# A change to a kernel

A Trainium2 kernel in raw Bass. Each change is traced through the code before it is run; then its result is given, and at the end why.

## The inputs

From the reference program:

~~~python
kernel_name = 'mk_gnn_resnorm_d1_gnn_r8_697fc6'
~~~

The reference program's inputs, by name, type and shape:

~~~text
x: float32 [6250, 256]
src: int32 [100000]
dst: int32 [100000]
L0_gnn_Wq: float32 [256, 256]
L0_gnn_bq: float32 [256]
L0_gnn_Wk: float32 [256, 256]
L0_gnn_bk: float32 [256]
L0_gnn_Wv: float32 [256, 256]
L0_gnn_bv: float32 [256]
L0_gnn_Wp: float32 [256, 256]
L0_gnn_bp: float32 [256]
L0_gnn_ln_g: float32 [256]
L0_gnn_ln_b: float32 [256]
L0_gnn_W1: float32 [1024, 256]
L0_gnn_b1: float32 [1024]
L0_gnn_W2: float32 [256, 1024]
L0_gnn_b2: float32 [256]
~~~

## The kernel

This version passes the check below. Parts that the changes do not touch are left out, as marked.

~~~python
import concourse.bass as bass
from concourse import mybir
from contextlib import ExitStack
P = 128
C, H = 256, 8
HD = C // H
HIDDEN = 4 * C
KC = C // P
FC = HIDDEN // P
ACC = C + H
TILES = 4
SLOTS = 8
HALF_TURN = SLOTS // 2
HALF = 16
WIN = 32
WINDOW_STARTS = (0, 10, 25, 41)
PAIR_TILES = 2 * TILES
# ... lines 18 to 26 left out
SB = 2 * P
X_SLOTS = 5
ST_SLOTS = 4
# ... lines 30 to 47 stand in the diff
    Q_UNITS = EARLY_Q + TURNS - 1
    Q_CHECKED = (PAIRS - 2) // 4
    ROWS = UNITS * SB
    KV_HALVES = sum(kv_halves(u) for u in range(UNITS))
    SUPERBLOCKS = -(-nodes // SB)
    FIRST_ROWS = nodes - (SUPERBLOCKS - 1) * SB
    WINDOWS = -(-nodes // P)
    CHECKED = PAIRS // 4
# ... lines 56 to 63 stand in the diff
    kv_dram = nc.dram_tensor("kv_rows", [KV_HALVES * P, 2 * C], f32).ap()
    q_dram = nc.dram_tensor("q_rows", [Q_UNITS * SB, C], f32).ap()
    agg_dram = nc.dram_tensor("agg_rows", [ROWS, ACC], f32).ap()
    ctx, early = ExitStack(), ExitStack()
    with ctx:
        def sb(name, shape, dt=f32, stack=ctx):
            return stack.enter_context(nc.sbuf_tensor(name, shape, dt))
        def sem(name):
            return ctx.enter_context(nc.semaphore(name))
        iota_row = sb("iota_row", [P, P])
        iota_col = sb("iota_col", [P, 1])
# ... lines 75 to 109 stand in the diff
        onehotT = sb("onehotT", [P, 4, 2 * P])
# ... lines 111 to 117 stand in the diff
        acc_sb = sb("acc_sb", [P, 4, ACC])
        agg_in = sb("agg_in", [P, 2, ACC])
# ... lines 120 to 127 left out
        hT = sb("hT", [P, KC, SB])
# ... lines 129 to 133 left out
        root = sb("root", [P, 4, 6])
        window_base = sb("window_base", [P, 1])
# ... lines 136 to 142 stand in the diff
        xT_parts = sb("xT_parts", [P, 2, 2, KC, SB], f32r, early)
        kv_out = sb("kv_out", [P, ST_SLOTS, 2, 2 * C], f32, early)
# ... lines 145 to 150 stand in the diff
        bank6 = ctx.enter_context(nc.psum_tensor("bank6", [P, 512], f32))
        bank7 = ctx.enter_context(nc.psum_tensor("bank7", [P, 512], f32))
        s_const = sem("constants_ready")
        s_ident = sem("ident_cleared")
        s_placer = sem("place_rows_ready")
# ... lines 156 to 162 stand in the diff
        s_w2 = sem("ffn2_weights_in")
        s_whi = sem("qkv_weights_hi")
        s_wlo = sem("qkv_weights_lo")
        s_bias = sem("bias_parts")
        s_lo = sem("bias_lo_row_in")
# ... lines 168 to 171 left out
        s_mm = sem("kv_projected")
# ... lines 173 to 185 left out
        s_tstart = sem("tile_starts_ready")
        s_start = sem("window_starts_ready")
# ... lines 188 to 193 stand in the diff
        s_qe = sem("q_rows_ready")
        s_prod = sem("prod_ready")
# ... lines 196 to 198 left out
        s_ev = sem("weighted_ready")
# ... lines 200 to 223 left out
        f_ev = sem("ffn1_biased")
# ... lines 225 to 254 left out
        s_gate_sp = sem("gate_sp")
        block = ctx.enter_context(nc.Block())
        def weight_part(t):
            return (slice(t, t + 1), slice(C, 3 * C)) if t < KC else (slice(0, KC), slice(0, C))
# ... lines 259 to 273 stand in the diff
                return TILES
            return sum((n // 2 * PAIR_TILES + 2 * t + n % 2) * P < EDGES for t in range(TILES))
        def pairs_needed(s):
            return min(4 * s + 3, PAIRS) if isinstance(s, int) else 4 * s + 3
        def general_tiles(eng, window_start=None, group_start=None, tile=None, window_end=None):
            with eng.Fori(0, WINDOWS) as w:
# ... lines 280 to 292 left out
        def on_general(eng, path):
            eng.wait_ge(s_flag, 1)
# ... lines 295 to 297 left out
        def gather_rows(rows, index):
            return nc.gpsimd.indirect_dma_start(
                out=rows, out_offset=None, in_=kv_dram,
                in_offset=bass.IndirectOffsetOnAxis(ap=index, axis=0))
# ... lines 302 to 309 left out
        def wv_transposes(bank=bank6):
            for a in range(2):
                for k in range(KC):
                    last = nc.tensor.transpose(bank[:, (a * KC + k) * P:(a * KC + k + 1) * P],
# ... lines 314 to 317 left out
        def bias_matmul(rows, col):
            cols = slice(col, col + rows.shape[1])
            nc.tensor.matmul(rows, one_rows[:], bias_rows[:, cols], start=True, stop=False)
        def out_projection():
            bias_matmul(bank6[:], 0)
            for a in range(2):
                for k in range(KC):
                    last = nc.tensor.matmul(bank6[:, a * C:(a + 1) * C],
# ... lines 326 to 332 left out
        def h_transposes():
            for k in range(KC):
                for a in range(2):
                    last = nc.tensor.transpose(bank7[:, k * SB + a * P:k * SB + (a + 1) * P],
                                               hn[:, a, k * P:(k + 1) * P], ident[:])
            return last
        def scale_hT():
            for k in range(KC):
                last = nc.scalar.activation(hT[:, k], bank7[:, k * SB:(k + 1) * SB], ACT.Identity,
                                            scale=lngb_sb[:, k, 0:1], bias=lngb_sb[:, k, 1:2])
            return last
        def ffn1_pair(pair, bank=bank7):
            for j in range(2):
                f = 2 * pair + j
                for k in range(KC):
                    last = nc.tensor.matmul(bank[:, j * SB:(j + 1) * SB],
# ... lines 349 to 351 left out
        def bias_pair(pair, bank=bank7):
            for j in range(2):
                f = 2 * pair + j
                last = nc.scalar.activation(hid[:, f], bank[:, j * SB:(j + 1) * SB], ACT.Identity,
# ... lines 356 to 359 left out
        def ffn2_part(fs, bank=bank6):
            if fs[0] == 0:
                bias_matmul(bank[:], 2 * C)
            for f in fs:
                for a in range(2):
                    last = nc.tensor.matmul(bank[:, a * C:(a + 1) * C], hid[:, f, a * P:(a + 1) * P],
# ... lines 366 to 370 left out
        def moments(tiles, step):
            rows = [(i, x2[:, i] if i < 2 else z[:, i - 2]) for i in range(tiles.start, tiles.stop)]
            step(*[nc.vector.bn_stats(stats[:, i], v) for i, v in rows])
            nc.vector.sem_inc(s_gate_dve, 1)
# ... lines 375 to 386 left out
        def scale_rows(to, rows, first, tiles=range(2)):
            for a in tiles:
                last = nc.scalar.activation(to[:, a], rows[:, a], ACT.Identity, scale=root[:, first + a, 0:1],
                                            bias=root[:, first + a, 5:6])
            return last
        def norm_rows(to, rows, first):
            for a in range(2):
                last = nc.vector.tensor_scalar(to[:, a], rows[:, a], mv[:, first + a, 0:1],
# ... lines 395 to 411 left out
        def _(sp):
# ... lines 413 to 421 left out
            def load_destination_rows(turn, t):
                cols = bass.ds(turn * (SLOTS * P) + t * (HALF_TURN * P), HALF_TURN * P)
                sp.dma_start(dst_rows[:, t], edge_dstT[:, cols]).then_inc(s_drow[t], 16)
# ... lines 425 to 427 left out
            load_weight(KC)
            sp.dma_start(bkv_sb[:], b_kv.broadcast_to([P, 2 * C])).then_inc(s_bq, 16)
            sp.dma_start(bq_sb[:], b_q.broadcast_to([P, C])).then_inc(s_bq, 16)
            for u in range(1, min(X_SLOTS, UNITS)):
# ... lines 432 to 437 stand in the diff
                load_destination_rows(0, t)
            for u in range(UNITS):
# ... lines 440 to 443 left out
                if u < EARLY_Q:
                    sp.wait_ge(s_qb, u + 1)
                    sp.dma_start(q_dram[u * SB:(u + 1) * SB, :].rearrange("(a p) n -> p a n", p=P), q_out[:, u])\
# ... lines 447 to 455 stand in the diff
            sp.wait_ge(s_qst, 16 * EARLY_Q)
            def pair_base(p):
                sp.sem_inc(s_gate_sp, 1)
                return sp.value_load(bases_sb[0:1, bass.ds(p, 1)], min_val=0, max_val=NODES - 1)
            def load_q_windows(p, slot):
# ... lines 461 to 463 left out
                for i in range(TILES):
                    sp.dma_start(qwin[WIN * i:WIN * (i + 1), slot], q_dram[bass.ds(base + WINDOW_STARTS[i], WIN), :])\
                        .then_inc(s_qwin[slot], 16)
            def load_next_rows(turn, t):
                sp.wait_ge(s_ohT, 4 * turn + 2 * t + 2)
                sp.sem_inc(s_gate_sp, 1)
                load_destination_rows(turn + 1, t)
            def load_sources(turn, parity, t):
                for b in range(4):
                    sp.wait_ge(s_kv[4 * t + b], 64 * (turn + 1))
                sp.sem_inc(s_gate_sp, 1)
                buffer = 2 * parity + t
                sp.dma_start(src_sb[:, buffer], edge_src[:, bass.ds((2 * turn + (4 + t)) * HALF, HALF)])\
                    .then_inc(s_src[buffer], 16)
            def load_q_unit(turn):
                if exists(turn - 1, Q_UNITS - EARLY_Q):
                    sp.wait_ge(f_qm, turn)
                    sp.sem_inc(s_gate_sp, 1)
                sp.dma_start(xq_sb[:], xT[:, bass.ds((turn + EARLY_Q) * SB, SB)].rearrange("(k p) n -> p k n", p=P))\
                    .then_inc(f_xq, 16)
            def store_q_unit(turn):
                sp.wait_ge(f_qb, turn + 1)
                sp.sem_inc(s_gate_sp, 1)
                sp.dma_start(q_dram[bass.ds((turn + EARLY_Q) * SB, SB), :].rearrange("(a p) n -> p a n", p=P), q_next[:])\
                    .then_inc(f_qst, 16)
            def store_sums(p, slot):
                base = pair_base(p)
                sp.wait_ge(s_accc, p + 1)
                if exists(p - 1, PAIRS):
                    sp.sem_inc(s_gate_sp, 1)
                    sp.wait_ge(s_aggst, 16 * p)
                sp.sem_inc(s_gate_sp, 1)
# ... lines 496 to 504 stand in the diff
                if (turn, i) in ((0, 7), (1, 1)):
                    k = turn
                    sp.dma_start(w1_sb[:, k * HIDDEN:(k + 1) * HIDDEN], w1T[k * P:(k + 1) * P, :]).then_inc(s_w1, 16)
                if (turn, i) in ((1, 3), (1, 5)):
                    fs = slice((i // 4) * FC // 2 * P, (i // 4 + 1) * FC // 2 * P)
                    sp.dma_start(w2_sb[:, (i // 4) * FC // 2 * C:(i // 4 + 1) * FC // 2 * C]
                                 .rearrange("p (k n) -> p k n", k=FC // 2),
                                 w2T[fs, :].rearrange("(k p) n -> p k n", p=P)).then_inc(s_w2, 16)
            def load_node_sums(s):
                sp.wait_ge(s_aggst, 16 * pairs_needed(s))
                if exists(s - 1, SUPERBLOCKS):
                    sp.sem_inc(s_gate_sp, 1)
                    sp.wait_ge(f_wv, s)
                sp.sem_inc(s_gate_sp, 1)
                load_sums(s).then_inc(f_agg, 16)
            def load_node_x(s):
                if exists(s - 1, SUPERBLOCKS):
                    sp.wait_ge(f_xx, s)
                sp.sem_inc(s_gate_sp, 1)
                load_x(s).then_inc(f_x, 16)
            def load_last_x(s):
                sp.wait_ge(f_x, 16 * s)
                sp.wait_ge(f_qst, 16 * (Q_UNITS - EARLY_Q))
                sp.sem_inc(s_gate_sp, 1)
                load_x(s, q_next).then_inc(f_x, 16)
            def store_nodes(s):
                sp.wait_ge(f_out, s + 1)
                if exists(s - 1, SUPERBLOCKS):
                    sp.sem_inc(s_gate_sp, 1)
                    sp.wait_ge(f_st, 16 * s)
                sp.sem_inc(s_gate_sp, 1)
# ... lines 536 to 571 left out
            last = SUPERBLOCKS - 1
# ... lines 573 to 575 left out
            for a in range(2):
                sp.wait_ge(f_out, SUPERBLOCKS + a)
                first = (last - 1) * SB + FIRST_ROWS + a * P
                sp.dma_start(out[first:first + P, :], y_out[:, a]).then_inc(f_st, 16)
            sp.wait_ge(f_st, 16 * (SUPERBLOCKS + 1))
            def general():
                sp.sem_inc(g_turn, 1)
                def window(w):
                    sp.wait_ge(g_turn, w * (HALVES * HALF) + 1)
                    sp.sem_inc(s_gate_sp, 1)
                    sp.dma_start(qwin[:, 0], q_dram[bass.ds(w * P, P), :]).then_inc(g_q, 16)
                def group(n, g):
                    sp.wait_ge(g_turn, n * HALF + 1)
                    sp.sem_inc(s_gate_sp, 1)
                    sp.dma_start(src_sb[:, 0], edge_src[:, bass.ds(g * HALF, HALF)]).then_inc(g_src, 16)
                    sp.dma_start(g_dst_sb[:], edge_dst[:, bass.ds(g * HALF, HALF)]).then_inc(g_dst, 16)
                def store(w):
                    sp.wait_ge(g_turn, (w + 1) * (HALVES * HALF) + 1)
                    sp.sem_inc(s_gate_sp, 1)
                    sp.dma_start(agg_dram[bass.ds(w * P, P), :], acc_sb[:, 0]).then_inc(g_st, 16)
                    sp.wait_ge(g_st, 16 * (w + 1))
                    sp.sem_inc(s_gate_sp, 1)
                general_tiles(sp, window_start=window, group_start=group, window_end=store)
                def nodes(s):
                    if exists(s - 1, SUPERBLOCKS):
                        sp.wait_ge(g_out, 16 * s)
                        sp.sem_inc(s_gate_sp, 1)
# ... lines 603 to 605 left out
                    sp.sem_inc(s_gate_sp, 1)
# ... lines 607 to 611 left out
        def _(pool):
            nc.gpsimd.memset(ident[:], 0.0).then_inc(s_ident, 1)
# ... lines 614 to 625 left out
            for i in range(TILES):
# ... lines 627 to 630 left out
            nc.gpsimd.memset(one_rows[:].bitcast(f32), 1.0).then_inc(s_const, 1)
            pool.wait_ge(s_ident, 1)
# ... lines 633 to 638 stand in the diff
            def edges(turn, r, parity):
                for i in range(SLOTS):
                    n = SLOTS * turn + i
# ... lines 642 to 644 left out
                    if i % 4 == 0:
                        pool.wait_ge(s_src[buffer], 16 * (r + 1))
# ... lines 647 to 653 stand in the diff
            def general():
                def group(n, g):
                    pool.wait_ge(g_src, 16 * (n + 1))
                def tile(m, n, i):
                    pool.wait_ge(g_turn, m + 1)
                    pool.sem_inc(s_gate_pool, 1)
                    gather_rows(kv[:, 0, 0, :], src_sb[:, 0, i:i + 1]).then_inc(g_kv[i], 16)
# ... lines 661 to 663 left out
        def _(pe):
            def split_matmul(rows, terms):
                passes = [(l[i], r[j]) for i, j in ((0, 0), (0, 1), (1, 0)) for l, r in terms]
                for n, (lhsT, rhs) in enumerate(passes):
                    last = nc.tensor.matmul(rows, lhsT, rhs, start=(n == 0), stop=(n == len(passes) - 1))
                return last
            def first_rows(rows):
# ... lines 671 to 680 left out
                for k in range(KC):
                    last = nc.tensor.matmul(rows, x_lo[k], w_hi[k], start=False, stop=(k == KC - 1))
                return last
            for u in range(UNITS):
                if u:
                    pe.wait_ge(s_xlo, u + 1)
                for a in range(kv_halves(u)):
# ... lines 688 to 690 left out
                    if n == 0:
                        first_rows(quad[:, 0, :]).then_inc(s_mm, 1)
# ... lines 693 to 696 left out
                    ) for k in range(KC)]).then_inc(s_mm, 1)
# ... lines 698 to 701 left out
                if u == 0:
                    pe.wait_ge(s_whi, KC + 1)
                    pe.wait_ge(s_wlo, KC + 1)
                for a in range(2):
                    rows = (bank4, bank5)[u % 2][:, a * C:(a + 1) * C]
                    last = split_matmul(rows, [(
# ... lines 708 to 710 left out
                last.then_inc(s_qm, 1)
# ... lines 712 to 716 left out
            def q_rows(n, slot, p, uses):
                pe.wait_ge(s_qwin[slot // 2], 64 * uses)
                pe.wait_ge(s_ohT, p + 1)
# ... lines 720 to 722 left out
                for i in range(TILES):
                    rows = slice(WIN * i, WIN * (i + 1))
                    last = nc.tensor.matmul(quad[:, i, 0:C], onehotT[rows, slot // 2, cols], qwin[rows, slot // 2],
                                            start=True, stop=True)
                last.then_inc(s_qe, 1)
            def sums(n, slot, p):
                pe.wait_ge(s_ev, n + 1)
                if slot % 2 == 0 and exists(p - 1, PAIRS):
                    pe.wait_ge(s_accc, p)
                for i in range(TILES):
                    last = nc.tensor.matmul(bank4[WIN * i:WIN * (i + 1), 0:ACC],
                                            onehot[:, slot // 2, TILES * (slot % 2) + i, :], ev[:, slot % 4, i],
                                            start=(slot % 2 == 0 and (i > 0 or not exists(p - 1, PAIRS))),
                                            stop=(slot % 2 == 1), skip_group_check=(i == 0))
                last.then_inc(s_part, 1)
            def project_q(turn):
                pe.wait_ge(f_xq, 16 * (turn + 1))
                if exists(turn - 3, SUPERBLOCKS):
                    pe.wait_ge(f_z, turn - 2)
# ... lines 742 to 749 stand in the diff
                    pe.wait_ge(f_qb, s + 2)
                if exists(s - 2, SUPERBLOCKS):
                    pe.wait_ge(f_z, s - 1)
                wv_transposes().then_inc(f_wvT, 1)
            def project_out(s):
# ... lines 755 to 762 stand in the diff
                if exists(s - 1, SUPERBLOCKS):
                    pe.wait_ge(f_ev, 4 * s)
                h_transposes().then_inc(f_hTp, 1)
            def ffn1(s, pair):
                pe.wait_ge(f_hT, s + 1)
                if pair == 0 and isinstance(s, int) and s == 0:
                    pe.wait_ge(s_w1, 32)
                if pair > 0:
                    pe.wait_ge(f_ev, 4 * s + pair)
                ffn1_pair(pair).then_inc(f_f1, 1)
            def ffn2(s, part):
# ... lines 774 to 781 left out
                last = ffn2_part(F2_PARTS[part])
                if part == 2:
                    last.then_inc(f_f2, 1)
            def edges(turn, r, parity):
                for i in range(SLOTS):
# ... lines 787 to 793 left out
                    if exists(n - 2, BATCHES):
                        sums(n - 2, (i - 2) % SLOTS, 4 * turn + (i - 2) // 2)
# ... lines 796 to 800 left out
            def node_steps(turn, i):
# ... lines 802 to 807 stand in the diff
                    transpose_wv(turn - 1)
# ... lines 809 to 816 left out
            pe.wait_ge(s_kvb, KV_HALVES)
            pe.wait_ge(s_qb, EARLY_Q)
            pe.wait_ge(s_chk, 8)
# ... lines 820 to 826 stand in the diff
            pe.wait_ge(f_gelu, s - 1)
# ... lines 828 to 848 left out
            pe.wait_ge(s_ev, BATCHES)
# ... lines 850 to 859 left out
            def general():
                def tile(m, n, i):
                    pe.wait_ge(g_oh, m + 1)
                    nc.tensor.transpose(bank4[:, 0:P], g_onehot[:], ident[:]).then_inc(g_ohT, 1)
# ... lines 864 to 869 left out
                def window(w):
                    pe.wait_ge(g_q, 16 * (w + 1))
                    pe.sem_inc(s_gate_pe, 1)
# ... lines 873 to 890 left out
        def _(act):
            def x_high(u):
                act.wait_ge(s_x[u % X_SLOTS], 16 * (u // X_SLOTS + 1))
                if u >= 2:
                    act.wait_ge(s_mm, 2 * u - 2)
                    act.wait_ge(s_qm, min(u - 1, EARLY_Q))
                nc.scalar.activation(xT_parts[:, u % 2, 0], xT_sb[:, u % X_SLOTS], ACT.Copy).then_inc(s_xhi, 1)
            def weight_high(t):
                ks, cols = weight_part(t)
                act.wait_ge(s_w[t], 16)
                nc.scalar.activation(wqkv_sb[:, 0, ks, cols], wqkv_in[:, ks, cols], ACT.Copy).then_inc(s_whi, 1)
            weight_high(0)
            x_high(0)
            for t in range(1, KC + 1):
# ... lines 905 to 910 stand in the diff
                    act.wait_ge(s_ohT, p)
                nc.scalar.activation(distance[:], dst_rows[:, slot // 2, slot % 2 * 2 * P:(slot % 2 + 1) * 2 * P],
                                     ACT.Abs, bias=minus_start[:, bass.ds(p, 1)]).then_inc(s_dist, 1)
# ... lines 914 to 916 left out
                nc.scalar.activation(onehotT[:, slot], distance[:], ACT.Relu, scale=-1.0, bias=one_col[:])                    .then_inc(s_ohT, 1)
            def exponent(n, slot):
                act.wait_ge(s_clip, n + 1)
                if exists(n - 1, BATCHES):
                    act.wait_ge(s_ev, n)
                if exists(n - 4, BATCHES):
                    act.wait_ge(s_part, n - 3)
                first = EX_COL + slot % 2 * TILES * H
# ... lines 925 to 928 left out
            def stage(p, slot):
# ... lines 930 to 932 left out
                nc.scalar.activation(staged[:, slot % 2], bank4[:, 0:ACC], ACT.Copy).then_inc(s_stc, 1)
            def copy_sums(p, slot):
                act.wait_ge(s_mrg, p + 1)
                if exists(p - 4, PAIRS):
                    act.wait_ge(s_aggst, 16 * (p - 3))
# ... lines 938 to 946 stand in the diff
                    act.wait_ge(f_hTp, c)
# ... lines 948 to 963 left out
            def ffn1_bias(s, pair):
# ... lines 965 to 967 left out
                bias_pair(pair).then_inc(f_ev, 1)
            def gelu(s, fs=range(FC)):
                act.wait_ge(f_ev, 4 * s + 4)
# ... lines 971 to 973 left out
            def last_gelus(s):
                act.wait_ge(f_f2, s)
                for f in range(FC):
                    act.wait_ge(f_f1, 4 * s + f // 2 + 1)
                    nc.scalar.activation(hid[:, f], quad[:, (2, 3, 0, 1)[f // 2], f % 2 * SB:(f % 2 + 1) * SB],
# ... lines 979 to 986 stand in the diff
                    copy_wv(turn - 1)
# ... lines 988 to 1014 left out
            act.wait_ge(s_kvb, KV_HALVES)
            act.wait_ge(s_qb, EARLY_Q)
            act.wait_ge(s_const, 9)
            nc.scalar.activation(bank5[:, IOTA_COL:IOTA_COL + WIN], iota_row[:, 0:WIN], ACT.Copy).then_inc(s_iota, 1)
            act.wait_ge(s_start, 1)
            act.wait_ge(s_rise, 2)
# ... lines 1021 to 1026 stand in the diff
            act.wait_ge(f_y, s)
            copy_wvT(bank4).then_inc(f_wvTc, 1)
# ... lines 1029 to 1039 left out
            def general():
                def tile(m, n, i):
                    act.wait_ge(g_ohT, m + 1)
                    nc.scalar.activation(onehotT[:, 0, 0:P], bank4[:, 0:P], ACT.Copy).then_inc(g_ohTc, 1)
# ... lines 1044 to 1062 left out
        def _(dve):
            def x_low(u):
                dve.wait_ge(s_xhi, u + 1)
                nc.vector.tensor_tensor(xT_parts[:, u % 2, 1], xT_sb[:, u % X_SLOTS],
                                        xT_parts[:, u % 2, 0].bitcast(f32), ALU.subtract).then_inc(s_xlo, 1)
            def add_biases(u):
                for a in range(kv_halves(u)):
                    n = 2 * u + a
                    dve.wait_ge(s_mm, n + 1)
# ... lines 1072 to 1105 left out
            def check_step(k):
# ... lines 1107 to 1120 left out
                if k == 2:
                    nc.vector.tensor_scalar(minus_start[:], bases_sb[:, 0:PAIRS], place_row[:], -1.0,
                                            ALU.add, ALU.mult).then_inc(s_start, 1)
                    nc.vector.tensor_tensor(base_rise[:], bases_sb[:, 1:PAIRS + 1], bases_sb[:, 0:PAIRS],
                                            ALU.subtract).then_inc(s_rise, 1)
# ... lines 1126 to 1133 left out
                if k == 5:
                    nc.vector.tensor_tensor(by_pair(beyond[:]), over_tiles(bases_sb[:, 1:PAIRS + 1]),
                                            by_pair(dst_sb[:]), ALU.subtract)
                    nc.vector.memset(parts[:, 2], -float(NO_NODE)).then_inc(s_chk, 1)
# ... lines 1138 to 1161 left out
            def set_flag():
# ... lines 1163 to 1168 left out
                nc.vector.tensor_tensor(slack[:, PAIRS + CHECKED:PAIRS + CHECKED + Q_CHECKED], q_ends[:],
                                        bases_sb[0:1, 5:PAIRS:4], ALU.subtract).then_inc(s_chk, 1)
# ... lines 1171 to 1177 left out
            def weight_low(t):
                ks, cols = weight_part(t)
                dve.wait_ge(s_whi, t + 1)
                nc.vector.tensor_tensor(wqkv_sb[:, 1, ks, cols], wqkv_in[:, ks, cols],
                                        wqkv_sb[:, 0, ks, cols].bitcast(f32), ALU.subtract).then_inc(s_wlo, 1)
            weight_low(0)
            x_low(0)
            for t in range(1, KC + 1):
                weight_low(t)
            x_low(1)
            dve.wait_ge(s_bq, 32)
            for u in range(UNITS):
# ... lines 1190 to 1195 stand in the diff
            def onehots(p, slot):
                if exists(p - 1, PAIRS):
# ... lines 1198 to 1200 left out
                nc.vector.tensor_tensor(onehot[:, slot],
                                        dloc[:, bass.ds(p * PAIR_TILES, PAIR_TILES)].unsqueeze(2)
                                        .broadcast_to([P, PAIR_TILES, WIN]),
                                        bank5[:, IOTA_COL:IOTA_COL + WIN].unsqueeze(1)
                                        .broadcast_to([P, PAIR_TILES, WIN]),
                                        ALU.is_equal).then_inc(s_oh, 1)
            def products(n, slot, turn):
                dve.wait_ge(s_kv[slot], 64 * turn + 16 * gathered(n))
                dve.wait_ge(s_qe, n + 1)
                if exists(n - 2, BATCHES):
                    dve.wait_ge(s_score, n - 1)
                nc.vector.tensor_tensor(prod[:, slot % 2].rearrange("p (i c) -> p i c", c=C), kv[:, slot, :, 0:C],
                                        quad[:, :, 0:C], ALU.mult).then_inc(s_prod, 1)
            def scores(n, slot):
# ... lines 1215 to 1217 left out
                nc.vector.tensor_reduce(score[:, slot % 2], prod[:, slot % 2].rearrange("p (h d) -> p h d", d=HD),
# ... lines 1219 to 1225 left out
            def weight(n, slot):
                dve.wait_ge(s_exp, n + 1)
                first = EX_COL + slot % 2 * TILES * H
                nc.vector.tensor_tensor(ev[:, slot % 4, :, 0:C].rearrange("p i (h d) -> p i h d", d=HD),
# ... lines 1230 to 1232 left out
                                        ALU.mult).then_inc(s_ev, 1)
# ... lines 1234 to 1264 left out
            def output(s, bank=bank6):
                dve.wait_ge(f_f2, s + 1)
                dve.wait_ge(f_xx, s + 1)
# ... lines 1268 to 1277 stand in the diff
                def step(*instructions):
# ... lines 1279 to 1294 left out
            def node_steps(turn, i):
                if i == 1 and exists(turn - 2, SUPERBLOCKS):
                    residual_twice(turn - 2)
                if i == 2 and exists(turn, Q_UNITS - EARLY_Q):
# ... lines 1299 to 1306 stand in the diff
                if i == 6 and exists(turn - 1, SUPERBLOCKS):
                    norm_roots(turn - 1)
            def edges(turn, r, parity):
                for i in range(SLOTS):
                    n = SLOTS * turn + i
                    if exists(n - 1, BATCHES):
                        clip(n - 1, (i - 1) % SLOTS)
# ... lines 1314 to 1347 left out
            def general():
                dve.wait_ge(g_turn, 1)
                nc.vector.memset(window_base[:], -float(P)).then_inc(g_win, 1)
                def window(w):
# ... lines 1352 to 1359 left out
                    dve.sem_inc(s_gate_dve, 1)
                def group(n, g):
                    dve.wait_ge(g_dst, 16 * (n + 1))
                    nc.vector.tensor_tensor(g_dloc[:], g_dst_sb[:], window_base[:].broadcast_to([P, HALF]),
                                            ALU.subtract).then_inc(g_loc, 1)
                    dve.wait_ge(g_loc, n + 1)
                def tile(m, n, i):
# ... lines 1367 to 1387 left out
                    dve.sem_inc(s_gate_dve, 1)
                def stored(w):
                    dve.wait_ge(g_st, 16 * (w + 1))
                    dve.sem_inc(s_gate_dve, 1)
                general_tiles(dve, window_start=window, group_start=group, tile=tile, window_end=stored)
                def nodes(s):
# ... lines 1394 to 1415 left out
                    dve.sem_inc(s_gate_dve, 1)
                general_nodes(dve, nodes)
            on_general(dve, general)
def kernel(**inputs):
# ... lines 1420 to 1426 left out
    src = np.concatenate([a["src"], np.zeros(fill, a["src"].dtype)])
    dst = np.concatenate([a["dst"], np.full(fill, NO_NODE, a["dst"].dtype)])
    order = np.arange(EDGE_COLS).reshape(PAIRS, TILES, 2).transpose(0, 2, 1).reshape(-1)
    tiles_dst = dst.reshape(EDGE_COLS, P)[order]
    rows_dst = np.full((TURNS * SLOTS, TILES, P), NO_NODE, dst.dtype)
    rows_dst[:BATCHES] = tiles_dst.reshape(BATCHES, TILES, P)
    firsts = np.minimum(np.arange(PAIRS) * PAIR_TILES * P, EDGES - 1)
    bases = np.concatenate([np.zeros(1, dst.dtype), dst[firsts[1:]], np.full(1, NODES - 1, dst.dtype)])
# ... lines 1435 to 1445 stand in the diff
        "edge_src": np.concatenate([src.reshape(EDGE_COLS, P)[order].T, np.zeros((P, 4 * HALF), src.dtype)], axis=1),
        "edge_dst": tiles_dst.T,
        "edge_dstT": np.repeat(rows_dst.transpose(1, 0, 2).reshape(TILES, -1), WIN, axis=0),
# ... lines 1449 to 1459 left out
~~~

## The check

Each version is built for the chip and then run in the instruction-level simulator with its race detector on. The run must end, and the outputs must be finite and agree with the reference within bounds. A version can fail by a data race, a semaphore race, a deadlock, NaN or inf, wrong values, a read of memory that it has not written, or a refusal by the build. The simulator fills memory that was never written with NaN and refuses most reads of bytes that still belong to an earlier tile.

## Change 1, to the kernel above

~~~diff
--- before.py
+++ after.py
@@ -30,18 +30,24 @@
 EARLY_Q = 2
 CHECK_FROM = 3
 CHECK_STEPS = 13
+BIAS_SPLIT = (14, 16, 18)
+X_TILE = TILES - 1
+X_COPIED = {5: 3, 7: 6}
 EX_COL = 0
 IOTA_COL = 2 * TILES * H
 GENERAL_STEPS = 15 + FC + 2 * NORM_STEPS
 def configure(nodes, edges):
     global NODES, EDGES, BATCHES, PAIRS, TURNS, HALVES, EDGE_COLS, FULL_TILES, REST
     global UNITS, ROWS, SUPERBLOCKS, FIRST_ROWS, WINDOWS, CHECKED, Q_UNITS, Q_CHECKED, LAST_TILES
-    global KV_HALVES
+    global KV_HALVES, LOOPED, LOOP_FROM, X_TILES
     NODES, EDGES = nodes, edges
     HALVES = -(-edges // (P * HALF))
     BATCHES = HALVES * HALF // TILES
     PAIRS = BATCHES // 2
     TURNS = -(-(BATCHES + 3) // SLOTS)
+    LOOPED = max(TURNS - 7, 0) // 2
+    LOOP_FROM = 6 if LOOPED else TURNS - 1
+    X_TILES = [(turn, i) for turn in range(TURNS) for i in x_slots(turn)]
     EDGE_COLS = BATCHES * TILES
     FULL_TILES, REST = divmod(edges, P)
     UNITS = max(-(-(nodes + STORE_ROWS) // SB), EARLY_Q)
@@ -56,8 +62,14 @@
     LAST_TILES = FULL_TILES - (PAIRS - 1) * PAIR_TILES
 def kv_halves(u):
     return 1 if u * SB + P >= NODES else 2
+def x_slots(turn):
+    if not isinstance(turn, int) or LOOP_FROM <= turn < LOOP_FROM + 2 * LOOPED:
+        return (7,)
+    return (5, 7) if turn < 2 else ()
+def x_index(turn, i):
+    return X_TILES.index((turn, i)) if isinstance(turn, int) else turn + (X_TILES.index((LOOP_FROM, i)) - LOOP_FROM)
 configure(6250, 100000)
-def gnn_program(nc, xT, x, w_qkvT, b_kv, b_q, wpT, b_rows, ln_gb, w1T, b1, w2T, edge_src, edge_dst, edge_dstT,
+def gnn_program(nc, xT, x, x_src, w_qkvT, b_kv, b_q, wpT, b_rows, ln_gb, w1T, b1, w2T, edge_src, edge_dst, edge_dstT,
                 bases, out):
     f32, f32r, i32 = mybir.dt.float32, mybir.dt.float32r, mybir.dt.int32
     ALU, ACT, AX = mybir.AluOpType, mybir.ActivationFunctionType, mybir.AxisListType
@@ -75,35 +87,31 @@
         ident = sb("ident", [P, P])
         one_rows = sb("one_rows", [2, P], f32r)
         one_col = sb("one_col", [P, 1])
-        tile_start = sb("tile_start", [P, 2, TILES])
         place_row = sb("place_row", [P, 1])
         place = sb("place", [P, 2, P])
         minus_start = sb("minus_start", [P, PAIRS])
         node_ends = sb("node_ends", [1, CHECKED])
         q_ends = sb("q_ends", [1, Q_CHECKED])
-        wq_sb = sb("wq_sb", [P, KC * C])
+        wqkv_in = sb("wqkv_in", [P, KC, 3 * C])
         bq_sb = sb("bq_sb", [P, C])
         xq_sb = sb("xq_sb", [P, KC, SB])
         q_next = sb("q_next", [P, 2, C])
         wp_sb = sb("wp_sb", [P, KC * C])
         w1_sb = sb("w1_sb", [P, KC * HIDDEN])
         w2_sb = sb("w2_sb", [P, FC * C])
-        bias_in = sb("bias_in", [1, 4 * C])
-        bias_rows = sb("bias_rows", [2, 4 * C], f32r)
-        bias_lo = sb("bias_lo", [1, 4 * C], f32r)
+        bias_rows = sb("bias_rows", [2, 6 * C], f32r)
         lngb_sb = sb("lngb_sb", [P, KC, 2])
         b1_sb = sb("b1_sb", [P, FC])
         general_flag = sb("general_flag", [1, 1], i32)
         bases_sb = sb("bases_sb", [P, PAIRS + 1], i32)
-        dst_sb = sb("dst_sb", [P, EDGE_COLS], i32)
         dloc = sb("dloc", [P, EDGE_COLS])
-        beyond = sb("beyond", [P, EDGE_COLS])
         base_rise = sb("base_rise", [P, PAIRS])
         carry_all = sb("carry_all", [P, PAIRS])
-        parts = sb("parts", [P, 3, PAIR_TILES + 1])
         margins = sb("margins", [P, 6])
         least = sb("least", [1, 4])
         slack = sb("slack", [1, PAIRS + CHECKED + Q_CHECKED])
+        xg = sb("xg", [P, len(X_TILES), C])
+        xgT = sb("xgT", [P, KC, P])
         src_sb = sb("src_sb", [P, 4, HALF], i32)
         dst_rows = sb("dst_rows", [P, 2, HALF_TURN * P], i32)
         distance = sb("distance", [P, 2 * P])
@@ -111,7 +119,6 @@
         onehot = sb("onehot", [P, 4, PAIR_TILES, WIN])
         staged = sb("staged", [P, 2, ACC])
         qwin = sb("qwin", [P, 4, C])
-        prod = sb("prod", [P, 2, TILES * C])
         score = sb("score", [P, 2, TILES * H])
         clipped = sb("clipped", [P, 2, TILES * H])
         ev = sb("ev", [P, 4, TILES, ACC])
@@ -136,7 +143,13 @@
         g_dst_sb = sb("g_dst_sb", [P, HALF], i32)
         g_dloc = sb("g_dloc", [P, HALF])
         g_onehot = sb("g_onehot", [P, P])
-        wqkv_in = sb("wqkv_in", [P, KC, 3 * C], f32, early)
+        bias_in = sb("bias_in", [1, 6 * C], f32, early)
+        bias_lo = sb("bias_lo", [1, 6 * C], f32r, early)
+        dst_sb = sb("dst_sb", [P, EDGE_COLS], i32, early)
+        beyond = sb("beyond", [P, EDGE_COLS], f32, early)
+        parts = sb("parts", [P, 3, PAIR_TILES + 1], f32, early)
+        tile_start = sb("tile_start", [P, 2, TILES], f32, early)
+        x_src_sb = sb("x_src_sb", [P, len(X_TILES)], i32, early)
         wqkv_sb = sb("wqkv_sb", [P, 2, KC, 3 * C], f32r, early)
         bkv_sb = sb("bkv_sb", [P, 2 * C], f32, early)
         xT_sb = sb("xT_sb", [P, X_SLOTS, KC, SB], f32, early)
@@ -145,6 +158,7 @@
         q_out = sb("q_out", [P, EARLY_Q, 2, C], f32, early)
         early.close()
         kv = sb("kv", [P, SLOTS, TILES, 2 * C])
+        prod = sb("prod", [P, 2, TILES * C])
         quad = ctx.enter_context(nc.psum_tensor("quad", [P, 4, 512], f32))
         bank4 = ctx.enter_context(nc.psum_tensor("bank4", [P, 512], f32))
         bank5 = ctx.enter_context(nc.psum_tensor("bank5", [P, 512], f32))
@@ -156,7 +170,6 @@
         s_place = sem("places_ready")
         s_w = [sem(f"qkv_weights_in{t}") for t in range(KC + 1)]
         s_bq = sem("qkv_biases_in")
-        s_wq = sem("q_weights_in")
         s_rows = sem("node_rows_in")
         s_wp = sem("out_weights_in")
         s_w1 = sem("ffn1_weights_in")
@@ -188,6 +201,12 @@
         s_dist = sem("distances_ready")
         s_qwin = [sem(f"q_window_in{t}") for t in range(4)]
         s_kv = [sem(f"kv_in{t}") for t in range(SLOTS)]
+        s_xsrc = sem("x_sources_in")
+        s_xg = sem("x_rows_in")
+        s_xrow = sem("x_tile_copied")
+        s_xgT = sem("x_rows_transposed")
+        s_xgTc = sem("x_columns_copied")
+        s_xkvm = sem("x_rows_projected")
         s_oh = sem("onehots_ready")
         s_ohT = sem("transposed_onehots_ready")
         s_stc = sem("sums_staged")
@@ -259,15 +278,13 @@
         def exists(n, count):
             return 0 <= n < count if isinstance(n, int) else True
         def turns(eng, body):
-            looped = max(TURNS - 7, 0) // 2
-            first = 6 if looped else TURNS - 1
-            for turn in range(first):
+            for turn in range(LOOP_FROM):
                 body(turn, turn // 2, turn % 2)
-            if looped:
-                with eng.Fori(3, 3 + looped) as r:
+            if LOOPED:
+                with eng.Fori(LOOP_FROM // 2, LOOP_FROM // 2 + LOOPED) as r:
                     body(2 * r, r, 0)
                     body(2 * r + 1, r, 1)
-            for turn in range(first + 2 * looped, TURNS):
+            for turn in range(LOOP_FROM + 2 * LOOPED, TURNS):
                 body(turn, turn // 2, turn % 2)
         def gathered(n):
             if not isinstance(n, int) or n < SLOTS:
@@ -432,6 +449,7 @@
                 load_unit(u)
             sp.dma_start(dst_sb[:], edge_dst).then_inc(s_dst, 16)
             sp.dma_start(bases_sb[:], bases.broadcast_to([P, PAIRS + 1])).then_inc(s_dst, 16)
+            sp.dma_start(x_src_sb[:], x_src).then_inc(s_xsrc, 16)
             for h in range(min(4, HALVES)):
                 sp.dma_start(src_sb[:, h], edge_src[:, h * HALF:(h + 1) * HALF]).then_inc(s_src[h], 16)
             for t in range(2):
@@ -447,9 +465,10 @@
                         .then_inc(s_qst, 16)
                 if u + X_SLOTS < UNITS:
                     load_unit(u + X_SLOTS)
+                if u == min(BIAS_SPLIT[2], UNITS - 1):
+                    sp.wait_ge(s_bias, 2)
+                    sp.dma_start(bias_rows[1:2].bitcast(f32), bias_lo[:].bitcast(f32)).then_inc(s_lo, 16)
                 if u == EARLY_Q - 1:
-                    sp.dma_start(wq_sb[:].rearrange("p (k n) -> p k n", k=KC),
-                                 w_qkvT[:, 0:C].rearrange("(k p) n -> p k n", p=P)).then_inc(s_wq, 16)
                     sp.dma_start(bias_in[:], b_rows).then_inc(s_rows, 16)
                     sp.dma_start(lngb_sb[:], ln_gb).then_inc(s_rows, 16)
                     sp.dma_start(b1_sb[:], b1).then_inc(s_rows, 16)
@@ -496,9 +515,6 @@
                 sp.dma_start(agg_dram[bass.ds(base, STORE_ROWS), :], acc_sb[FIRST_OUT:FIRST_OUT + STORE_ROWS, slot])\
                     .then_inc(s_aggst, 16)
             def load_weights(turn, i):
-                if (turn, i) == (0, 6):
-                    sp.wait_ge(s_bias, 2)
-                    sp.dma_start(bias_rows[1:2].bitcast(f32), bias_lo[:].bitcast(f32)).then_inc(s_lo, 16)
                 if (turn, i) == (0, 5):
                     sp.dma_start(wp_sb[:].rearrange("p (k n) -> p k n", k=KC),
                                  wpT.rearrange("(k p) n -> p k n", p=P)).then_inc(s_wp, 16)
@@ -633,6 +649,13 @@
             pool.wait_ge(s_placer, TILES)
             nc.gpsimd.affine_select(out=ident[:], in_=ident[:], compare_op=ALU.not_equal, fill=1.0,
                                     base=0, pattern=[[-1, P]], channel_multiplier=1).then_inc(s_const, 1)
+            pool.wait_ge(s_xsrc, 16)
+            for k in range(len(X_TILES)):
+                pool.wait_ge(s_mm, min(4 + 2 * k, KV_HALVES))
+                nc.gpsimd.indirect_dma_start(
+                    out=xg[:, k, :], out_offset=None, in_=x,
+                    in_offset=bass.IndirectOffsetOnAxis(ap=x_src_sb[:, k:k + 1], axis=0)).then_inc(s_xg, 16)
+            pool.wait_ge(s_lo, 16)
             for t in range(min(ST_SLOTS, UNITS)):
                 pool.wait_ge(s_kvst[t], 16 * (-(-(UNITS - t) // ST_SLOTS)))
             pool.wait_ge(s_qst, 16 * EARLY_Q)
@@ -647,7 +670,7 @@
                     if exists(n - SLOTS, BATCHES):
                         pool.wait_ge(s_ev, n - SLOTS + 1)
                     pool.sem_inc(s_gate_pool, 1)
-                    for t in range(gathered(n)):
+                    for t in range(X_TILE if i in x_slots(turn) else gathered(n)):
                         col = (i % 4) * TILES + t
                         gather_rows(kv[:, i, t, :], src_sb[:, buffer, col:col + 1]).then_inc(s_kv[i], 16)
             turns(pool, edges)
@@ -742,8 +765,22 @@
                 for a in range(2):
                     for k in range(KC):
                         last = nc.tensor.matmul(bank6[:, a * C:(a + 1) * C], xq_sb[:, k, a * P:(a + 1) * P],
-                                                wq_sb[:, k * C:(k + 1) * C], start=(k == 0), stop=(k == KC - 1))
+                                                wqkv_in[:, k, 0:C], start=(k == 0), stop=(k == KC - 1))
                 last.then_inc(f_qm, 1)
+            def transpose_x(turn, i):
+                if exists(turn - 2, SUPERBLOCKS):
+                    pe.wait_ge(f_ev, 4 * (turn - 1))
+                k = x_index(turn, i)
+                pe.wait_ge(s_xrow, k + 1)
+                for j in range(KC):
+                    last = nc.tensor.transpose(bank7[:, j * P:(j + 1) * P], distance[:, j * P:(j + 1) * P], ident[:])
+                last.then_inc(s_xgT, 1)
+            def project_x(turn, i):
+                pe.wait_ge(s_xgTc, x_index(turn, i) + 1)
+                bias_matmul(bank7[:], 4 * C)
+                for j in range(KC):
+                    last = nc.tensor.matmul(bank7[:], xgT[:, j], wqkv_in[:, j, C:3 * C], start=False, stop=(j == KC - 1))
+                last.then_inc(s_xkvm, 1)
             def transpose_wv(s):
                 pe.wait_ge(f_wv, s + 1)
                 if exists(s + 1, Q_UNITS - EARLY_Q):
@@ -755,8 +792,6 @@
                 pe.wait_ge(f_wvTc, s + 1)
                 if isinstance(s, int) and s == 0:
                     pe.wait_ge(s_wp, 16)
-                    pe.wait_ge(s_bias, 2)
-                    pe.wait_ge(s_lo, 16)
                 out_projection().then_inc(f_y, 1)
             def transpose_h(s):
                 pe.wait_ge(f_hn, s + 1)
@@ -802,6 +837,10 @@
                 ends = isinstance(turn, int) and turn == TURNS - 1
                 if i <= 3 and exists(turn - 2, SUPERBLOCKS):
                     ffn1(turn - 2, i)
+                if i + 3 in x_slots(turn):
+                    transpose_x(turn, i + 3)
+                if i + 2 in x_slots(turn):
+                    project_x(turn, i + 2)
                 if i == 1 and exists(turn, Q_UNITS - EARLY_Q):
                     project_q(turn)
                 if i == 3 and exists(turn - 1, SUPERBLOCKS):
@@ -820,7 +859,8 @@
             nc.tensor.transpose(bank6[0:1, 0:P], margins[:, 4:5], ident[:]).then_inc(s_chkT, 1)
             pe.wait_ge(s_iota, 1)
             q_rows(0, 0, 0, 1)
-            pe.wait_ge(s_wq, 16)
+            pe.wait_ge(s_bias, 2)
+            pe.wait_ge(s_lo, 16)
             pe.wait_ge(s_chk, 11)
             turns(pe, edges)
             s = SUPERBLOCKS - 1
@@ -905,6 +945,9 @@
                 weight_high(t)
             for u in range(1, UNITS):
                 x_high(u)
+                if u == min(BIAS_SPLIT[0], UNITS - 1):
+                    act.wait_ge(s_rows, 16 * 3)
+                    nc.scalar.activation(bias_rows[0:1], bias_in[:], ACT.Copy).then_inc(s_bias, 1)
             def transposed_onehots(p, slot, uses):
                 act.wait_ge(s_drow[slot // 2], 16 * uses)
                 if exists(p - 1, PAIRS):
@@ -938,9 +981,22 @@
                 nc.scalar.activation(acc_sb[:, slot], bank4[:, 0:ACC], ACT.Copy).then_inc(s_accc, 1)
             def select_carry(p, slot):
                 nc.scalar.activation(place[:, slot % 2, 0:1], carry_all[:, bass.ds(p, 1)], ACT.Copy).then_inc(s_csel, 1)
-            def split_biases():
-                act.wait_ge(s_rows, 16 * 3)
-                nc.scalar.activation(bias_rows[0:1], bias_in[:], ACT.Copy).then_inc(s_bias, 1)
+            def copy_x_rows(turn, i):
+                act.wait_ge(s_ohT, 4 * turn + (i - 5) // 2 + 3)
+                nc.scalar.activation(distance[:], xg[:, bass.ds(x_index(turn, i), 1), :].rearrange("p k n -> p (k n)"),
+                                     ACT.Copy).then_inc(s_xrow, 1)
+            def copy_x_columns(turn, i):
+                k = x_index(turn, i)
+                act.wait_ge(s_xgT, k + 1)
+                if exists(k - 1, len(X_TILES)):
+                    act.wait_ge(s_xkvm, k)
+                nc.scalar.activation(xgT[:].rearrange("p k n -> p (k n)"), bank7[:, 0:KC * P], ACT.Copy)\
+                    .then_inc(s_xgTc, 1)
+            def copy_x_kv(turn, i):
+                act.wait_ge(s_xkvm, x_index(turn, i) + 1)
+                if exists(turn - 1, TURNS):
+                    act.wait_ge(s_ev, SLOTS * (turn - 1) + i + 1)
+                nc.scalar.activation(kv[:, i, X_TILE, :], bank7[:], ACT.Copy).then_inc(s_kv[i], 16)
             def norm_h(c):
                 act.wait_ge(f_ln, NORM_STEPS * (c + 1))
                 if exists(c - 1, SUPERBLOCKS):
@@ -979,8 +1035,13 @@
                                          ACT.Gelu, bias=b1_sb[:, f:f + 1]).then_inc(f_tail, 1)
             def node_steps(turn, i):
                 ends = isinstance(turn, int) and turn == TURNS - 1
-                if i == 4 and isinstance(turn, int) and turn == 0:
-                    split_biases()
+                for j in x_slots(turn):
+                    if i == X_COPIED[j]:
+                        copy_x_kv(turn, j)
+                if i + 4 in x_slots(turn):
+                    copy_x_rows(turn, i + 4)
+                if i + 3 in x_slots(turn):
+                    copy_x_columns(turn, i + 3)
                 if i <= 3 and exists(turn - 2, SUPERBLOCKS):
                     ffn1_bias(turn - 2, i)
                 if i == 3 and exists(turn - 1, SUPERBLOCKS):
@@ -1021,6 +1082,7 @@
             act.wait_ge(s_place, 2)
             for p in range(2):
                 transposed_onehots(p, p, 1)
+            act.wait_ge(s_xg, 16 * len(X_TILES))
             turns(act, edges)
             s = SUPERBLOCKS - 1
             act.wait_ge(f_wvT, s + 1)
@@ -1190,6 +1252,10 @@
                 add_biases(u)
                 if u + 2 < UNITS:
                     x_low(u + 2)
+                if u == min(BIAS_SPLIT[1], UNITS - 1):
+                    dve.wait_ge(s_bias, 1)
+                    nc.vector.tensor_tensor(bias_lo[:], bias_in[:], bias_rows[0:1].bitcast(f32), ALU.subtract)\
+                        .then_inc(s_bias, 1)
                 for k in range(CHECK_STEPS):
                     if u == min(CHECK_FROM + k, UNITS - 1):
                         check_step(k)
@@ -1268,10 +1334,6 @@
                 if exists(s - 1, SUPERBLOCKS):
                     dve.wait_ge(f_out, s)
                 output_sum(bank).then_inc(f_z, 1)
-            def split_biases():
-                dve.wait_ge(s_bias, 1)
-                nc.vector.tensor_tensor(bias_lo[:], bias_in[:], bias_rows[0:1].bitcast(f32), ALU.subtract)\
-                    .then_inc(s_bias, 1)
             def norm_tiles(c):
                 return slice(0 if exists(c, SUPERBLOCKS) else 2, 4 if exists(c - 2, SUPERBLOCKS) else 2)
             def norm_step(c, steps):
@@ -1299,8 +1361,6 @@
                     q_bias(turn)
                 if i == 3 and exists(turn - 1, SUPERBLOCKS):
                     normalise(turn - 1)
-                if i == 5 and isinstance(turn, int) and turn == 0:
-                    split_biases()
                 if i == 5 and exists(turn - 1, SUPERBLOCKS):
                     residual(turn - 1)
                     norm_moments(turn - 1)
@@ -1435,11 +1495,12 @@
     arrays = {
         "xT": np.concatenate([x.T, np.zeros((C, (Q_UNITS + 1) * SB - NODES), x.dtype)], axis=1),
         "x": x,
+        "x_src": src.reshape(EDGE_COLS, P)[order][[(SLOTS * turn + i) * TILES + X_TILE for turn, i in X_TILES]].T,
         "w_qkvT": np.concatenate([a[p + "Wq"], a[p + "Wk"], a[p + "Wv"]], axis=0).T,
         "b_kv": np.concatenate([a[p + "bk"], a[p + "bv"]])[None],
         "b_q": a[p + "bq"][None],
         "wpT": a[p + "Wp"].T,
-        "b_rows": np.concatenate([a[p + "bp"], a[p + "bp"], a[p + "b2"], a[p + "b2"]])[None],
+        "b_rows": np.concatenate([a[p + "bp"], a[p + "bp"], a[p + "b2"], a[p + "b2"], a[p + "bk"], a[p + "bv"]])[None],
         "ln_gb": np.stack([a[p + "ln_g"], a[p + "ln_b"]], axis=1).reshape(KC, P, 2).transpose(1, 0, 2),
         "w1T": a[p + "W1"].T, "b1": a[p + "b1"].reshape(FC, P).T,
         "w2T": a[p + "W2"].T,
~~~

### Trace

1. The diff, hunk by hunk.
 - Constants: `BIAS_SPLIT`, `X_TILE = 3`, `X_COPIED = {5: 3, 7: 6}`; `LOOPED`, `LOOP_FROM`, `X_TILES`; helpers `x_slots`, `x_index`.
 - SBUF: `wq_sb` goes and `wqkv_in` becomes permanent; `bias_in`, `bias_lo`, `dst_sb`, `beyond`, `parts`, `tile_start`, `x_src_sb` go to `early`; `xg`, `xgT` are new; `prod` moves after `early.close()`.
 - Semaphores: `s_wq` out; `s_xsrc`, `s_xg`, `s_xrow`, `s_xgT`, `s_xgTc`, `s_xkvm` in.
 - SP: loads `x_src_sb`; moves the `bias_rows[1:2]` DMA into the unit loop; drops the wq load.
 - Pool: gathers x rows early, waits `s_lo`, gathers three tiles in x slots.
 - PE: `project_q` reads `wqkv_in`; `transpose_x`, `project_x` use bank7.
 - ACT: `copy_x_rows`, `copy_x_columns`, `copy_x_kv`; bias split moved.
 - DVE: bias split moved. Host: `x_src`, wider `b_rows`.

2. Counts. EDGES = 100000, HALVES = ceil(100000/2048) = 49, BATCHES = 196, PAIRS = 98, TURNS = ceil(199/8) = 25. LOOPED = 9, LOOP_FROM = 6, so turns 6..23 loop and 24 remains. X_TILES is (0,5),(0,7),(1,5),(1,7), then (6,7)..(23,7): 22 entries. `configure` calls `x_slots` after LOOP_FROM is set, and `x_slots` is defined before the call. `x_index(6,7)` = 4; symbolic: turn + (4-6) = turn-2, giving 4. Consistent. Slot (23,7) has n = 191, below 196. UNITS: about 25, with NODES 6250; SUPERBLOCKS = 25.

3. Does `i + 3 in x_slots(turn)` interleave correctly? For j = 7: ACT row copy at i = 3, PE transpose at i = 4, ACT column copy at i = 4, PE project at i = 5, ACT kv copy at i = 6. For j = 5: row copy at i = 1, transpose 2, column copy 2, project 3, kv copy 3. In turns 0 and 1 the j = 5 kv copy at i = 3 precedes the j = 7 row copy at i = 3 in ACT code. The order of producers is forward in i, so no cycle appears there.

4. Can the bank7 use collide with FFN1? `transpose_x` waits `f_ev >= 4*(turn-1)` when turn-2 exists. For superblock turn-2, all four pairs biased gives 4*(turn-2)+4 = 4*(turn-1). Right. At i = 4 PE has already issued `ffn1(turn-2, 3)` at i = 3. The ACT `ffn1_bias(turn-2, 3)` is at ACT i = 3; ACT `copy_x_columns` at i = 4. The column copy wait for `s_xgT` follows the bias in code order. After that `project_x` at i = 5 writes bank7 once `s_xgTc` shows the copy done. Then `copy_x_kv` reads at i = 6. The next user is `transpose_h`, which lies in the left-out node steps; its printed waits are `f_hn` and `f_ev >= 4*s`, neither naming the x copy.

5. Is `h_transposes` ordered after `copy_x_kv`? `f_hn` comes from `norm_h(c)` on ACT, whose call place is left out. Should `norm_h` follow `copy_x_kv` at i = 6 in the ACT program, an ACT completion would order it, since the increment is on a later ACT instruction in a strict FIFO. `norm_moments` at DVE i = 5 and `norm_roots(turn-1)` at i = 6 precede it, so `norm_h` falls at i = 6 or later. Within one ACT node step the x copy is first in `node_steps`. This closes for loop turns as far as the printed lines show.

6. Does `copy_x_rows` overwrite `distance` safely? It waits `s_ohT >= 4*turn + (i-5)//2 + 3`; for i = 7 that is 4*turn+4, for i = 5 it is 4*turn+3. Initially two one-hots were made, p = 0, 1; turn 0 then makes p = 2..5. At ACT i = 3 of turn t, the wait 4t+4 needs p up to 4t+3, so two pairs made in that turn. At i = 1, 4t+3 needs one. Both are ACT's own increments, so a turn whose one-hots come after these steps would stop ACT. The calls are in left-out lines; SP's `load_next_rows` waits 4*turn+2t+2, which fits one one-hot per pair of slots. One made by i = 1 and one more by i = 3 satisfies it; the choice of formula (3 at i = 1, 4 at i = 3) matches that.
 Then the next one-hot overwrites `distance`, and must follow PE's `transpose_x`. `copy_x_columns` at ACT i = 4 waits `s_xgT`, so a one-hot after it follows; for j = 5, columns at i = 2 precede the next one. That closes the WAR hazard.

7. Does `xgT` hold? `copy_x_columns` waits `s_xkvm >= k` for k > 0: earlier projection done. For symbolic k, `exists` is True. Fine.

8. kv slot, tile 3. `copy_x_kv` writes `kv[:, i, 3]` after `s_ev >= 8*(turn-1)+i+1`, the weight step of the previous batch in that slot, n = 8(turn-1)+i. `products` reads before that. Is this reachable? At turn t, i = 6, j = 7: n-8 = 8t-1. Its weight occurs about three steps later, around i = 2 of turn t. Reachable; for j = 5 at i = 3, batch 8t-3 likewise. For turn 0, `kv` overlays `early`, whose users include `xT_parts` and `kv_out`; does ACT know those are finished? Pool waits `s_kvst`, `s_qst` and `s_lo`, but ACT's kv write at turn 0 follows only its own waits and `s_xkvm`, which follows PE's `q_rows`.

9. Trace that order. kv spans SLOTS*TILES*2C*4 = 64 KiB per partition; slot 5 tile 3 starts at (5*4+3)*2048 = 47104. Early order: `bias_in` 6144, `bias_lo` 6144, `dst_sb` 3136, `beyond` 3136, `parts` 108, `tile_start` 32, `x_src_sb` 88, giving about 18.8 KB; `wqkv_sb` 12288 to about 31 KB, `bkv_sb` 2048 to 33 KB, `xT_sb` 5*2048 = 10240 to 43.4 KB, `xT_parts` 8192 to about 51.5 KB, `kv_out` 4*4096 = 16 KB to about 67.9 KB, then `q_out` 4 KB. So slot 5 tile 3 (47104..49152) lies in `xT_parts`, read by PE; slot 7 tile 3 (63488..65536) lies in `kv_out`, read by SP's store DMA. PE's reads end before `s_xkvm`. For `kv_out`, an order is needed to the `s_kvst` completion.

10. ACT at (0, 6): does anything before it depend on `s_kvst`? ACT first waits `s_ohT`, `s_xgT`, `s_xkvm`. In turn 0 ACT's `exponent` at n = 0 waits `s_clip`, which follows DVE scores, `products(0)` and `s_kv[0]`: gathers issued by Pool only after its waits on all `s_kvst` and `s_qst`. By i = 6 the exponent of an earlier batch precedes it in ACT order (DVE clips n-1 in slot i). Also PE's `q_rows(0,...)` needs `s_qwin`, loaded from `q_dram` after SP's `s_qst`. For j = 5 at i = 3, the `s_mm`-type reads of `xT_parts` are behind PE FIFO, DVE's `x_low` writes are behind `s_xlo`. So both close through left-out but indicated calls. `prod`, after kv, starts at 64 KiB and covers `kv_out`'s tail and `q_out`; DVE writes it after `s_kv` waits, which follow Pool's waits.

11. Semaphore `s_kv[i]`: 16 from ACT plus 48 from three gathers equals 64, matching 64*(turn+1). ACT adds 16 with an immediate on a compute instruction; is mixing DMA and ACT increments a semaphore race? The waits are for the full 64 total, met only by all four. The ACT increment for turn t+1 needs `s_ev` of turn t, so it follows the DVE wait. SP's `load_sources` wait `s_kv[4*t+b] >= 64*(turn+1)` is another reader: ACT's next increment could come with SP still waiting, yet the `>=` remains true, and Pool's next gathers depend on SP's loaded sources while ACT's does not. For slot 7, SP waits 64*(turn+1) on the current turn's gathers; ACT adds 16 for turn t+1 six steps into that turn. A value 64(t+1) requires all turn-t increments before any t+1 increment, since `s_ev` for (t, 7) follows DVE's wait on 64(t+1). The wait cannot be met early; SP passing late is harmless for data.

12. `gathered(n)`: DVE waits 64*turn + 16*gathered(n). For symbolic, TILES. Same for the x slots. Turn 24 has none.

13. Early reads. Pool's x gathers read `x_src_sb` after `s_xsrc`; `xg` is permanent. ACT waits `s_xg >= 352`. `dst_sb` and `beyond` are consumed in checks, `bias_in` and `bias_lo` in the bias split; Pool's gathers into kv slots 0..2 overlay them: `dst_sb` at 12288, in slot 1. Order: SP loads windows after `bases`, but Pool waits only `s_kvst`, `s_qst`, `s_lo`, `s_mm`, besides `s_xsrc`, `s_src` and the semaphores of its constants. Check steps run at u = 3..15 in DVE; `s_kvst` of the last unit follows DVE's `add_biases(24)`, later in DVE FIFO. `parts` and `tile_start` too, if no later read exists; `margins` serves the final transpose. `general()` reloads into `g_dst_sb`. ACT's use of `bias_in` precedes DVE's `bias_lo`; SP's `s_lo` follows. Fine.

14. `project_q` reads fp32 `wqkv_in` with fp32 `xq_sb`: legal. `project_x` mixes f32r bias rows and fp32 `xgT` in one accumulation group, as `out_projection` does. `bias_rows[:, 4C:6C]` is [bk, bv]. Space: removals `wq_sb` 2048, against `xg` 22528, `wqkv_in` +6144 moved, `xgT` 1024, `bias_rows` +2048; about 16 KB of small tensors and `prod` 8 KB move into the overlay. Net growth: 22528+6144+1024+2048-2048 = 29.7 KB, less `bias_in` and `bias_lo` 8192, `dst_sb` 3136, `beyond` 3136, leaving about 15 KB, less `prod`'s 8 KB partly over the 72 KB early region, which matches kv 64 KB + 8 KB. The total cannot be formed.

15. Weighing: the riskiest access is ACT's write of `kv[:, 7, 3]` over `kv_out` at turn 0, closed by the exponent chain to Pool's `s_kvst` wait. The second is bank7 against `h_transposes`, resting on left-out call order. No certain fault was found, so the forecast is a pass, with the left-out schedule as the doubt.

Verdict before the run: it passes the check (chance of passing: 66 in 100).

### Result

The version failed with a data race.

~~~text
RaceCondition: Single-core race (core 0)
WRITE(kv) without proper synchronization with prior op READ(x_src_sb) that updates x_rows_in to 16, but this WRITE only waited on x_rows_in >= 0. The current op is SDMA packets on SWDGE queue 0 (qPoolDynamic) engines 0,1,2,3,4,5,6,7,8,9,10,11,12,13,14,15 (#31 on engine 0).
Prior Instruction I-2824 :  PL DMACopy out=[dt.float32@xg_set:[[5632, 128], [1, 256]]] in=[dt.float32@x_set:[[256, 6250], [1, 256]], dt.int32@x_src_sb_set:[[22, 128], [1, 1]], R[Pool_last_index_2822]] queue=qPoolDynamic mode=Copy oob_is_err=True cce_op=AluOpType.bypass single_packet=False ant_dge_precooked=False  update:S[x_rows_in]+=16
Current Instruction I-2948 :  PL DMACopy out=[dt.float32@kv_set+4608:[[16384, 128], [1, 512]]] in=[dt.float32@kv_rows_set:[[512, 6272], [1, 512]], dt.int32@src_sb_set+9:[[64, 128], [1, 1]], R[Pool_last_index_2946]] queue=qPoolDynamic mode=Copy oob_is_err=True cce_op=AluOpType.bypass single_packet=False ant_dge_precooked=False  update:S[kv_in2]+=16
~~~

## Trying a fix

The message sets two Pool DMAs against each other. I-2824 is an early x gather reading `x_src_sb`, whose completion takes x_rows_in (`s_xg`) to 16; I-2948 gathers into kv+4608 with src_sb+9, which is `kv[:, 2, 1, :]`, bytes 18432 to 20479. The change puts `x_src_sb` in `early`: 6144 + 6144 + 3136 + 3136 + 108 + 32 places it near 18700, inside that tile, before padding. Pool waits `s_kvst`, `s_qst` and `s_lo`, never `s_xg`; only ACT does. Sharing Pool's queue does not order packets across the sixteen engines. A repair must make Pool await all 22 index reads, 16 * len(X_TILES), before the first kv gather. One wait beside the `s_lo` wait covers them and keeps the overlay. The other early buffers' printed readers have waits behind them.

~~~diff
--- before.py
+++ after.py
@@ -656,4 +656,5 @@
                     out=xg[:, k, :], out_offset=None, in_=x,
                     in_offset=bass.IndirectOffsetOnAxis(ap=x_src_sb[:, k:k + 1], axis=0)).then_inc(s_xg, 16)
+            pool.wait_ge(s_xg, 16 * len(X_TILES))
             pool.wait_ge(s_lo, 16)
             for t in range(min(ST_SLOTS, UNITS)):
~~~

The wait for 352 counts every x gather, so each read of `x_src_sb` ends before Pool issues a gather into `kv`. It cannot deadlock: those 22 gathers stand earlier in Pool's program and need only `s_xsrc` and `s_mm`, capped at KV_HALVES. Space is unchanged. The remaining risk is a second fault hidden by this first race: ACT's writes into slots 5 and 7, `prod` over `kv_out` and `q_out`, or bank7 against left-out steps. A pass is likelier than not. Chance of passing: 77 in 100.

The patched version stopped with an error in the simulator.

~~~text
RuntimeError: Attempt to update semaphore #157 kv_in5 but it's being used by a software dma
~~~

### A second try, on top of the first

The first race is no longer reported; a second fault, which it hid, now shows. kv_in5 is `s_kv[5]`. Pool's gathers for slot 5 raise it by software DMA, and `copy_x_kv` raises it from ACT by 16 on an activation; the simulator refuses that mixture. The trace checked only the sum, 48 + 16. Slot 7 has the same slip. ACT therefore needs its own semaphore, and `products` must wait on it too. Without ACT's 16, both readers of `s_kv` wait too high. Slot 5 lacks 32 after turn 1; slot 7 lacks 32 after turn 1 and 16 more in each loop turn, so turn 6 ends at 448 - 48 = 400, the looped form 48 * turn + 112. SP's `load_sources` needs only the DMA count, since ACT never reads `src_sb`.

~~~diff
--- before.py
+++ after.py
@@ -208,4 +208,5 @@
         s_xgTc = sem("x_columns_copied")
         s_xkvm = sem("x_rows_projected")
+        s_xkv = sem("x_kv_copied")
         s_oh = sem("onehots_ready")
         s_ohT = sem("transposed_onehots_ready")
@@ -291,4 +292,11 @@
                 return TILES
             return sum((n // 2 * PAIR_TILES + 2 * t + n % 2) * P < EDGES for t in range(TILES))
+        def kv_count(turn, slot, tiles=TILES):
+            if isinstance(turn, int):
+                return 64 * turn + 16 * (tiles - sum(slot in x_slots(t) for t in range(turn + 1)))
+            passed = sum(slot in x_slots(t) for t in range(LOOP_FROM))
+            if slot in x_slots(turn):
+                return 48 * turn + 16 * (LOOP_FROM + tiles - 1 - passed)
+            return 64 * turn + 16 * (tiles - passed)
         def pairs_needed(s):
             return min(4 * s + 3, PAIRS) if isinstance(s, int) else 4 * s + 3
@@ -490,5 +498,5 @@
             def load_sources(turn, parity, t):
                 for b in range(4):
-                    sp.wait_ge(s_kv[4 * t + b], 64 * (turn + 1))
+                    sp.wait_ge(s_kv[4 * t + b], kv_count(turn, 4 * t + b))
                 sp.sem_inc(s_gate_sp, 1)
                 buffer = 2 * parity + t
@@ -998,5 +1006,5 @@
                 if exists(turn - 1, TURNS):
                     act.wait_ge(s_ev, SLOTS * (turn - 1) + i + 1)
-                nc.scalar.activation(kv[:, i, X_TILE, :], bank7[:], ACT.Copy).then_inc(s_kv[i], 16)
+                nc.scalar.activation(kv[:, i, X_TILE, :], bank7[:], ACT.Copy).then_inc(s_xkv, 1)
             def norm_h(c):
                 act.wait_ge(f_ln, NORM_STEPS * (c + 1))
@@ -1273,5 +1281,7 @@
                                         ALU.is_equal).then_inc(s_oh, 1)
             def products(n, slot, turn):
-                dve.wait_ge(s_kv[slot], 64 * turn + 16 * gathered(n))
+                dve.wait_ge(s_kv[slot], kv_count(turn, slot, gathered(n)))
+                if slot in x_slots(turn):
+                    dve.wait_ge(s_xkv, x_index(turn, slot) + 1)
                 dve.wait_ge(s_qe, n + 1)
                 if exists(n - 2, BATCHES):
~~~

Every `s_kv` now has only Pool's DMAs as writers, and `s_xkv` only ACT, whose copies run in the order of X_TILES, so `x_index` plus one counts them. The counts join at both loop ends. The new risks are a left-out wait on `s_kv` that still expects 64 a turn, a left-out call of `products` with an unexpected turn, and one more wait per loop turn on DVE. Later turns are untried, so another hidden race remains possible. Chance of passing: 72 in 100.

The patched version passed the check.

The last run confirms both repairs together, in the simulator only, as the patched version was not run on a chip. The second patch was not run without the first. They cure both faults and keep the change; the `s_xg` wait also holds back slots 0 and 1, giving up their overlap with the x gathers. The first try's "A repair must" is too strong: keeping the 88 bytes per partition of `x_src_sb` outside `early` would end this race too, and of the gathers into `kv` only those that reach its bytes need the wait. "The trace checked only the sum" is false: step 11 asked about "mixing DMA and ACT increments" and checked their order.

## Why change 1 failed

The Trainium skill's DMA page gives the rule for the race: the completion semaphore orders a dependent DMA, the shared queue does not. `act.wait_ge(s_xg, 16 * len(X_TILES))` holds ACT only, and Pool waits for `s_ev` only from n = 8 on. Before the change there was neither an x gather nor an `x_src_sb` under `kv`.

The second fault turns on who may raise a semaphore. The same page says to dedicate a semaphore to DMA, and the simulator refuses an update from elsewhere while a software DMA uses it. Before the change each printed increment of an `s_kv` came from Pool's `gather_rows`. An ordered sum of 64 does not lift the refusal.

Whether a chip would be harmed by the race was not tried: both faults were reported by the simulator.

The trace in hindsight. Step 13 missed the first fault. It says "Pool's gathers into kv slots 0..2 overlay them", and step 9 had already put the end of `x_src_sb` near 18.8 KB, inside slot 2. Yet for `x_src_sb` step 13 checked the arrival (`s_xsrc`) and stopped at "ACT waits `s_xg >= 352`", without asking whether the gathers' end was known to Pool.

Its own list, "Pool waits only `s_kvst`, `s_qst`, `s_lo`, `s_mm`", lacks `s_xg`; comparing it with each DMA that reads an early buffer would have shown the gap before the run.

Step 11 came close to the second fault. It asked whether "mixing DMA and ACT increments" is a semaphore race, and answered from the total and the order of increments. It did not ask whether a compute engine may raise a semaphore that a software DMA uses. Listing the writers of `s_kv[5]` and `s_kv[7]` would have shown Pool's DMAs and ACT on one semaphore.

The early byte sums in step 9 and the counts in step 2 recount correctly. Step 14's "about 16 KB of small tensors" does not agree with step 9's sum of about 18.8 KB, but neither fault depends on it. Step 15 ranked `kv_out` as the riskiest overlay; that store has Pool's `s_kvst` wait, while the reads of the index buffer had no wait that reached Pool.

To carry over. When a buffer moves into memory that is later reused, list every DMA that reads or writes it, one that reads it as the index operand of an indirect DMA included, and find the wait on each one's completion semaphore that reaches the engine issuing the overwrite. When a compute engine takes over part of a DMA's work, give it its own semaphore and recount the waits on the old one.
